# A change to a kernel

A Trainium2 kernel in raw Bass. Each change is traced through the code before it is run; then its result is given, and at the end why.

## The inputs

From the reference program:

~~~python
kernel_name = 'mk_seq_preln_d2_jaxref_r8_5f078e'
~~~

The reference program's inputs, by name, type and shape:

~~~text
L0_attn_x: float32 [4, 1024, 128]
L0_attn_Wq: float32 [1024, 128]
L0_attn_Wk: float32 [1024, 128]
L0_attn_Wv: float32 [1024, 128]
L0_attn_Wo: float32 [128, 1024]
L0_ffn_gate_w: float32 [8, 128]
L0_ffn_gate_b: float32 [8]
L0_ffn_expert_bias: float32 [8]
L0_ffn_w1: float32 [8, 128, 512]
L0_ffn_b1: float32 [8, 512]
L0_ffn_w2: float32 [8, 512, 128]
L0_ffn_b2: float32 [8, 128]
L1_attn_wq: float32 [128, 128]
L1_attn_w_down: float32 [128, 64]
L1_attn_wk_up: float32 [64, 128]
L1_attn_wv_up: float32 [64, 128]
L1_attn_wo: float32 [128, 128]
L1_ffn_gate_w: float32 [8, 128]
L1_ffn_w1: float32 [8, 128, 352]
L1_ffn_w2: float32 [8, 352, 128]
L1_ffn_w3: float32 [8, 128, 352]
L1_ffn_sw1: float32 [128, 192]
L1_ffn_sw2: float32 [192, 128]
L1_ffn_sw3: float32 [128, 192]
~~~

## The kernel

This version passes the check below. Parts that the changes do not touch are left out, as marked.

~~~python
from contextlib import ExitStack
import concourse.bass as bass
from concourse import mybir
ACT = mybir.ActivationFunctionType
ALU = mybir.AluOpType
AX_X = mybir.AxisListType.X
F32 = mybir.dt.float32
F32R = mybir.dt.float32r
BF16 = mybir.dt.bfloat16
I32 = mybir.dt.int32
U32 = mybir.dt.uint32
P = 128
D = 128
BATCH, SEQ = 4, 1024
TILES = SEQ // P
TOKENS = BATCH * SEQ
ALL_TILES = TOKENS // P
HALF = 512
LN_EPS = 1e-5
def ge(eng, sem, value):
    if isinstance(value, int) and value <= 0:
        return
    eng.wait_ge(sem, value)
def of(dram, index):
    if isinstance(index, int):
        return dram[index]
    names = "abcde"[:len(dram.shape) - 1]
    rest = " ".join(names[1:])
    return dram[bass.ds(index, 1)].rearrange(f"z {' '.join(names)} -> (z {names[0]}) {rest}")
# ... lines 30 to 32 left out
    def scope(self, ctx):
        return Kit(self.nc, ctx, self.passed)
    def sb(self, name, shape, dt=F32):
        return self.ctx.enter_context(self.nc.sbuf_tensor(name, shape, dt))
    def ps(self, name, shape, dt=F32):
        return self.ctx.enter_context(self.nc.psum_tensor(name, shape, dt))
    def ge_apart(self, eng, sem, value):
        ge(eng, sem, value)
        if not isinstance(value, int):
            eng.sem_inc(self.passed, 1)
# ... lines 43 to 62 left out
        self.nc, self.kit = nc, kit
# ... lines 64 to 98 left out
        shape = [P, TILES, D]
        rows = self.xflat[:, bass.ds(b * SEQ, SEQ)].rearrange("p (t d) -> p t d", d=D)
# ... lines 101 to 116 left out
        turned = [k.ps(f"{tag}_turned{i}", [P, SEQ]) for i in range(2)]
        turn_done, xt_done, high_done, low_done = (sem(f"{tag}_{n}") for n in ("turn", "xt", "high", "low"))
        stored = [sem(f"{tag}_stored{i}") for i in range(2)]
# ... lines 120 to 174 left out
    chunks, at = [], 0
    for half in range(2):
# ... lines 177 to 183 left out
CHUNKS, P_COLS = chunk_plan()
NCH = len(CHUNKS)
GROUPS = [(0, 4), (4, 6), (6, 8), (8, 12)]
DIAGONAL_GROUPS = (0, 3)
def attention0(nc, kit, sem, x, xt_dram, w_dram, ones, scale, clamp):
    PAIRS = w_dram.shape[0]
    UNITS = BATCH * PAIRS
# ... lines 191 to 193 left out
    with ExitStack() as ctx:
# ... lines 195 to 204 left out
        q_st = [k.sb(f"a0_q{i}", [P, 2, SEQ], F32R) for i in range(2)]
# ... lines 206 to 208 left out
        prob = [k.sb(f"a0_p{i}", [P, P_COLS]) for i in range(2)]
        part = k.sb("a0_part", [P, 2, SEQ])
# ... lines 211 to 213 left out
        ot = k.sb("a0_ot", [P, SEQ])
        score_ps = k.ps("a0_score", [P, 2, 2, HALF])
        out_ps = k.ps("a0_out", [P, 2, HALF])
        misc = k.ps("a0_misc", [P, 2, HALF])
# ... lines 218 to 228 left out
        scored, tanh_done, exp_done, masked = (sem(f"a0_{n}") for n in ("scored", "tanh", "exp", "masked"))
# ... lines 230 to 233 left out
        out_evac = [sem(f"a0_out_evac{i}") for i in range(2)]
# ... lines 235 to 242 left out
        def exists(u):
            return not isinstance(u, int) or 0 <= u < UNITS
# ... lines 245 to 248 left out
        def load_unit(sp, n, p):
            if not exists(n):
                return
            kit.ge_apart(sp, w_split, n - 1)
            sp.dma_start(w[p][:], of(w_dram, n & (PAIRS - 1))[:, 0:2, :]).then_inc(w_loaded[p], 16)
# ... lines 254 to 304 left out
        def pool_step(pool, u, p):
            for g in DIAGONAL_GROUPS:
                if exists(u):
                    kit.ge_apart(pool, exp_done, u * len(GROUPS) + g + 1)
                    for i in range(*GROUPS[g]):
                        blk = chunk_of(prob[p], i, (0, P))
                        last = nc.gpsimd.affine_select(out=blk, in_=blk, compare_op=ALU.is_ge, fill=0.0, base=0,
                                                       pattern=[[0, 2], [1, P]], channel_multiplier=-1)
                    last.then_inc(masked, 1)
                if g == 0:
                    split_w(pool, u + 2, p)
# ... lines 316 to 364 left out
        def pe_scores(pe, u, p, i):
            half, j, width, _ = CHUNKS[i]
            q0 = half * HALF + HALF - width
            if i == 0:
                pe.wait_ge(stacked, (u + 1) * (16 * STACK_DMAS))
            ge(pe, tanh_done, u * NCH + i - 1)
            for h in range(2):
                for st in (kh_st, kl_st):
                    last = nc.tensor.matmul(score_ps[:, i % 2, h, 0:width], st[p][:, h, j * P:(j + 1) * P],
                                            q_st[p][:, h, q0:q0 + width], start=st is kh_st, stop=st is kl_st)
            last.then_inc(scored, 1)
# ... lines 376 to 553 left out
        def steps(eng, step):
            for u in range(-1, 4):
                step(eng, u, u % 2)
            looped = (UNITS - 5) // 2
            with eng.Fori(0, looped) as it:
                for par in range(2):
                    step(eng, it * 2 + (4 + par), par)
            for u in range(4 + 2 * looped, UNITS + 2):
                step(eng, u, u % 2)
        with nc.Block() as block:
# ... lines 564 to 581 left out
            def _(dve):
                nc.vector.memset(spread[:].bitcast(F32), 0.0).then_inc(spread_made, 1)
                dve.wait_ge(spread_made, 1)
                for half in range(2):
                    for h in range(2):
                        row = 32 * (2 * half + h)
                        nc.vector.memset(spread[row:row + 1, half, h * DH:(h + 1) * DH].bitcast(F32), 1.0)\
                            .then_inc(spread_made, 1)
                steps(dve, dve_step)
PAGE = 32
# ... lines 592 to 598 stand in the diff
        k = kit.scope(ctx)
        L = wdown_dram.shape[1]
# ... lines 601 to 603 left out
        wv = k.sb("p1_wv", [L, P])
        rope = k.sb("p1_rope", [P, 2, SEQ])
# ... lines 606 to 613 stand in the diff
        lat_ps = k.ps("p1_lat_ps", [L, SEQ])
        v_ps = k.ps("p1_v_ps", [P, SEQ])
# ... lines 616 to 622 stand in the diff
            def _(sp):
                for dst, src in ((wq, wq_dram), (wd, wdown_dram), (wk, wk_dram), (wv, wv_dram), (rope, rope_dram)):
                    sp.dma_start(dst[:], src).then_inc(w_loaded, 16)
                sp.sem_inc(part_free, 1)
                sp.sem_inc(plain_done, 1)
                sp.dma_start(xt[:, 0:SEQ], xt_dram[0, 0]).then_inc(x_loaded, 16)
                with sp.Fori(0, BATCH) as b:
                    kit.ge_apart(sp, plain_done, b * 2 + 1)
                    kit.ge_apart(sp, x_loaded, b * 16 + 16)
                    nxt = b + 1
                    sp.dma_start(xt[:, bass.ds((nxt & 1) * SEQ, SEQ)], of(xt_dram, nxt & (BATCH - 1))[0])\
# ... lines 634 to 644 stand in the diff
                        sp.dma_start(dst[q], vp[:, :, q * QUAD:(q + 1) * QUAD, :]).then_inc(stored, 16)
                    sp.wait_ge(stored, b * (16 * (2 * PARTS + QUADS)) + 16 * (2 * PARTS + QUADS))
                    sp.sem_inc(part_free, 1)
                sp.wait_ge(x_loaded, 16 * (BATCH + 1))
            @block.tensor
            def _(pe):
                pe.wait_ge(w_loaded, 16 * 5)
                with pe.Fori(0, BATCH) as b:
# ... lines 653 to 655 left out
                    for half in range(2):
                        mm = nc.tensor.matmul(lat_ps[:, half * HALF:(half + 1) * HALF], wd[:], x_cols(half),
# ... lines 658 to 675 left out
            def _(act):
                act.wait_ge(v_set, 2)
                act.sem_inc(v_done, 1)
                act.sem_inc(v_out, 1)
                act.sem_inc(hi_done, 1)
                with act.Fori(0, BATCH) as b:
                    act.wait_ge(lat_done, b + 1)
                    act.wait_ge(v_done, b + 1)
                    nc.scalar.copy(lat[:], lat_ps[:]).then_inc(lat_out, 1)
                    act.wait_ge(part_free, b + 1)
# ... lines 686 to 693 stand in the diff
            @block.vector
            def _(dve):
                nc.vector.memset(vp[:], 0.0).then_inc(v_set, 1)
                dve.wait_ge(v_set, 1)
                nc.vector.memset(vp[:, :, :, DH1:DH1 + 1], 1.0).then_inc(v_set, 1)
                dve.wait_ge(w_loaded, 16 * 5)
                dve.sem_inc(sin_done, 1)
                dve.sem_inc(lo_done, 1)
                with dve.Fori(0, BATCH) as b:
                    for i in range(2):
                        n = b * 2 + i
                        dve.wait_ge(plain_done, n + 2)
                        dve.wait_ge(lo_done, n + 1)
                        dve.wait_ge(hi_done, n + 1)
                        nc.vector.tensor_tensor(t_cos[:], plain[:], rope[:, 0, :], ALU.mult).then_inc(cos_done, 1)
                        nc.vector.tensor_tensor(t_sin[:], partner[:], rope[:, 1, :], ALU.mult).then_inc(sin_done, 1)
                        dve.wait_ge(cos_done, n + 1)
# ... lines 711 to 836 stand in the diff
            for s in range(SLOTS):
# ... lines 838 to 901 stand in the diff
            for s in range(SLOTS):
                result[s] = []
                for kind, arg, last in by_slot[s]:
                    result[s].append((kind, arg, last, first + at, at))
                    at += 1
            return result
# ... lines 908 to 978 stand in the diff
            for u in (-1, 0):
                plain(u)
            looped = (UNITS - BUFS) // BUFS
            with eng.Fori(0, looped) as it:
                for i in range(BUFS):
                    step(eng, it * BUFS + (1 + i), (1 + i) % BUFS, lambda k, i=i: it + (1 + i + k) // BUFS)
            for u in range(1 + looped * BUFS, UNITS + 1):
                plain(u)
# ... lines 987 to 1006 stand in the diff
            @block.tensor
            def _(pe):
# ... lines 1009 to 1026 stand in the diff
        wo = k.sb("po_wo", [P, D])
        turned = k.sb("po_turned", [P, SEQ])
        turned_ps = k.ps("po_turned_ps", [P, SEQ])
# ... lines 1030 to 1038 stand in the diff
                sp.dma_start(wo[:], wo_dram).then_inc(w_loaded, 16)
            @block.tensor
            def _(pe):
                pe.wait_ge(w_loaded, 16)
                with pe.Fori(0, BATCH) as b:
                    pe.wait_ge(staged, b + 1)
                    for t in range(TILES):
                        mm = nc.tensor.transpose(turned_ps[:, t * P:(t + 1) * P], here[:, t * P:(t + 1) * P], ident[:])
# ... lines 1047 to 1049 left out
                    for t in range(TILES):
                        mm = nc.tensor.matmul(y_ps[:, t * P:(t + 1) * P], turned[:, t * P:(t + 1) * P], wo[:],
                                              start=True, stop=True)
                    mm.then_inc(y_done, 1)
            @block.scalar
            def _(act):
                with act.Fori(0, BATCH) as b:
                    act.wait_ge(turn_done, b + 1)
# ... lines 1058 to 1069 stand in the diff
def norm_and_gate(nc, kit, sem, tag, x, ident, eps, gate_dram, bias_dram, xn_all, xt_all, logits, sp_work,
                  pool_work, dve_work):
    E = gate_dram.shape[1]
    with ExitStack() as ctx:
# ... lines 1074 to 1079 left out
        turned = [k.ps(f"{tag}_turned{i}", [P, SEQ]) for i in range(2)]
# ... lines 1081 to 1158 left out
def route(nc, kit, sem, tag, logits, choices, starts_dram, rows_of, weights, tile_expert):
    E = logits.shape[2]
# ... lines 1161 to 1165 left out
        shape, wide_shape = [P, ALL_TILES, E], [P, ENTRIES, E]
        m = [k.sb(f"{tag}_m{i}", [P, ALL_TILES]) for i in range(2)]
        at_max = k.sb(f"{tag}_at_max", shape)
        first = k.sb(f"{tag}_first", [P, ALL_TILES])
        number = k.sb(f"{tag}_number", [P, 1, E])
        one = k.sb(f"{tag}_one", wide_shape)
        left = k.sb(f"{tag}_left", shape)
# ... lines 1173 to 1177 left out
        row = k.sb(f"{tag}_row", [P, ENTRIES])
# ... lines 1179 to 1186 left out
        step, exp_done, exp_in, made = (sem(f"{tag}_{n}") for n in ("step", "exp", "exp_in", "made"))
# ... lines 1188 to 1288 left out
    number = xn_all[:, :, D]
# ... lines 1290 to 1303 left out
    N = x_rows.shape[0]
# ... lines 1305 to 1318 left out
        turned = [k.ps(f"{tag}_turned{i}", [P, HALF]) for i in range(2)]
# ... lines 1320 to 1323 left out
        stored = [sem(f"{tag}_stored{i}") for i in range(XS)]
# ... lines 1325 to 1329 left out
        def exists(u):
            return not isinstance(u, int) or 0 <= u < N
# ... lines 1332 to 1338 left out
        def pool_step(pool, u, q):
            m, r = u - 1, (q - 1) % XS
            if exists(m):
                kit.ge_apart(pool, y_out, m + 1)
                kit.ge_apart(pool, entry_done, m + 1)
                nc.gpsimd.indirect_dma_start(
                    out=y_entries, out_offset=bass.IndirectOffsetOnAxis(ap=entry[r][:], axis=0),
                    in_=ys[r][:], in_offset=None).then_inc(stored[r], 16)
# ... lines 1347 to 1432 left out
        def steps(eng, step):
            for u in range(-1, START):
                step(eng, u, u % XS)
            looped = (N - AHEAD - START) // XS
            with eng.Fori(0, looped) as it:
                for i in range(XS):
                    step(eng, it * XS + (START + i), (START + i) % XS)
            for u in range(START + XS * looped, N + 1):
                step(eng, u, u % XS)
# ... lines 1442 to 1462 left out
    RING = 4
# ... lines 1464 to 1467 left out
        added, stored = sem(f"{tag}_added"), sem(f"{tag}_stored")
        per_part = 1 if weights is None else 2
        parts = [(b, c) for b in range(BATCH) for c in range(choices)]
# ... lines 1471 to 1500 left out
    ROWS, NC = w2_dram.shape[:2]
# ... lines 1502 to 1582 left out
    N = tiles_of_rows(1, E)
# ... lines 1584 to 1626 left out
def ffn1(nc, kit, sem, x, ident, eps, gate_dram, starts_dram, numbers_dram, wa_dram, wb_dram, sw1_dram, sw3_dram, sw2_dram,
         out):
    E = gate_dram.shape[1]
    N = tiles_of_rows(2, E)
    x_rows = nc.dram_tensor("f1_x_rows", [N, P, D + 1], F32).ap()
# ... lines 1632 to 1677 left out
def transformer_kernel(nc, x_in, l0_attn_w, gate0, gate0_bias, starts0, numbers0, wa_0, wb_0,
# ... lines 1679 to 1681 left out
    with ExitStack() as ctx:
        kit = Kit(nc, ctx, ctx.enter_context(nc.semaphore("passed")))
        def in_stage(stage, *args):
            taken = []
            def sem(name):
                taken.append(nc.alloc_semaphore(name=name))
                return taken[-1]
            stage(nc, kit, sem, *args)
            nc.clear_and_free_semaphores(taken)
            nc.all_engine_barrier()
        x = kit.sb("x", [P, ALL_TILES, D])
        ident = kit.sb("ident", [P, P])
        ones = kit.sb("ones", [P, 32])
# ... lines 1695 to 1701 stand in the diff
        in_stage(attention0, x, xt0, l0_attn_w, ones, DH0 ** -0.5, CLAMP)
        in_stage(ffn0, x, ident, eps, gate0, gate0_bias, starts0, numbers0, wa_0, wb_0)
# ... lines 1704 to 1711 stand in the diff
    import numpy as np
    theta = 10000.0
    inverse = 1.0 / theta ** (np.arange(0, DH1, 2, dtype=np.float32) / DH1)
    angle = np.outer(np.arange(SEQ, dtype=np.float32), inverse)
    table = np.empty((D, 2, SEQ), np.float32)
    for d in range(D):
        pair = d % DH1 // 2
# ... lines 1719 to 1721 left out
def kernel(L0_attn_x, L0_attn_Wq, L0_attn_Wk, L0_attn_Wv, L0_attn_Wo, L0_ffn_gate_w, L0_ffn_gate_b,
# ... lines 1723 to 1776 left out
    for name, array in laid_out.items():
        array = np.ascontiguousarray(array)
        arrays[f"in_{name}"] = array
        args.append(nc.dram_tensor(f"in_{name}", array.shape, mybir.dt.from_np(array.dtype), kind="ExternalInput").ap())
# ... lines 1781 to 1784 left out
~~~

## The check

Each version is built for the chip and then run in the instruction-level simulator with its race detector on. The run must end, and the outputs must be finite and agree with the reference within bounds. A version can fail by a data race, a semaphore race, a deadlock, NaN or inf, wrong values, a read of memory that it has not written, or a refusal by the build. The simulator fills memory that was never written with NaN and refuses most reads of bytes that still belong to an earlier tile. The race detector takes semaphore waits and drains, with what follows from them, as order. Queue order serves between TensorE's matmuls and transposes, except in the row-tile case below; on another engine it does not order a compute instruction's write after an earlier compute instruction's read, whatever the distance. It also counts as data races, when nothing orders them, two engines on one PSUM bank and 32-partition quadrant, reads included; two matmuls from different row tiles of one tiling mode into one bank and quadrant; and two Pool instructions in which different Q7 cores both read or both write the same 16 partitions, the cores being counted from each operand's start partition. A wait on an engine's compute instruction covers its earlier compute instructions. Most reads of SBUF or PSUM bytes last written under another tensor's name are refused, padding included.

## Change 1, to the kernel above

~~~diff
--- before.py
+++ after.py
@@ -592,7 +592,7 @@
 HEADS1, DH1 = 16, 8
 QUAD = 4
 QUADS = HEADS1 // QUAD
-PARTS = 3
+PARTS = 2
 V_COLS = 32
 def project1(nc, kit, sem, ident, xt_dram, wq_dram, wdown_dram, wk_dram, wv_dram, rope_dram, parts_dram, v_dram):
     with ExitStack() as ctx:
@@ -606,8 +606,7 @@
         xt = k.sb("p1_xt", [P, 2 * SEQ])
         lat = k.sb("p1_lat", [L, SEQ])
         t_cos, t_sin = k.sb("p1_tcos", [P, SEQ]), k.sb("p1_tsin", [P, SEQ])
-        rest = k.sb("p1_rest", [P, SEQ])
-        part = [k.sb(f"p1_part{i}", [P, PARTS, SEQ], BF16) for i in range(2)]
+        part = [k.sb(f"p1_part{i}", [P, PARTS, SEQ], F32R) for i in range(2)]
         vp = k.sb("p1_v", [P, TILES, HEADS1, V_COLS])
         plain = k.ps("p1_plain", [P, SEQ])
         partner = k.ps("p1_partner", [P, SEQ])
@@ -616,7 +615,7 @@
         w_loaded, x_loaded, v_set = sem("p1_w_loaded"), sem("p1_x_loaded"), sem("p1_v_set")
         lat_done, lat_out, v_done, v_out = (sem(f"p1_{n}") for n in ("lat_done", "lat_out", "v_done", "v_out"))
         plain_done, cos_done, sin_done, rot_done = (sem(f"p1_{n}") for n in ("plain", "cos", "sin", "rot"))
-        hi_done, rest_done, mid_done, lo_done = (sem(f"p1_{n}") for n in ("hi", "rest", "mid", "lo"))
+        hi_done, lo_done = (sem(f"p1_{n}") for n in ("hi", "lo"))
         stored, x_free, part_free, v_free = (sem(f"p1_{n}") for n in ("stored", "x_free", "part_free", "v_free"))
         with nc.Block() as block:
             @block.sync
@@ -634,11 +633,10 @@
                         .then_inc(x_loaded, 16)
                     for i in range(2):
                         sp.wait_ge(hi_done, b * 2 + i + 2)
-                        sp.wait_ge(mid_done, b * 2 + i + 1)
                         kit.ge_apart(sp, lo_done, b * 2 + i + 2)
                         for a in range(PARTS):
                             dst = of(parts_dram, b)[i * PARTS + a]
-                            sp.dma_start(dst, part[i][:, a, :]).then_inc(stored, 16)
+                            sp.dma_start(dst, part[i][:, a, :].bitcast(F32)).then_inc(stored, 16)
                     sp.wait_ge(v_out, b + 2)
                     dst = of(v_dram, b)
                     for q in range(QUADS):
@@ -686,8 +684,6 @@
                     for i in range(2):
                         act.wait_ge(rot_done, b * 2 + i + 1)
                         nc.scalar.copy(part[i][:, 0, :], t_cos[:]).then_inc(hi_done, 1)
-                        act.wait_ge(rest_done, b * 2 + i + 1)
-                        nc.scalar.copy(part[i][:, 1, :], rest[:]).then_inc(mid_done, 1)
                     act.wait_ge(v_done, b + 2)
                     nc.scalar.copy(vp[:, :, :, 0:DH1], v_ps[:].rearrange("p (t h d) -> p t h d", t=TILES, d=DH1))\
                         .then_inc(v_out, 1)
@@ -711,126 +707,143 @@
                         dve.wait_ge(sin_done, n + 2)
                         nc.vector.tensor_tensor(t_cos[:], t_cos[:], t_sin[:], ALU.add).then_inc(rot_done, 1)
                         dve.wait_ge(hi_done, n + 2)
-                        nc.vector.tensor_tensor(rest[:], t_cos[:], part[i][:, 0, :], ALU.subtract)\
-                            .then_inc(rest_done, 1)
-                        dve.wait_ge(mid_done, n + 1)
-                        nc.vector.tensor_tensor(part[i][:, 2, :], rest[:], part[i][:, 1, :], ALU.subtract)\
+                        nc.vector.tensor_tensor(part[i][:, 1, :], t_cos[:], part[i][:, 0, :].bitcast(F32), ALU.subtract)\
                             .then_inc(lo_done, 1)
-def attention1(nc, kit, sem, ident, parts_dram, v_dram, out, scale):
+def attention1(nc, kit, sem, parts_dram, v_dram, out, ident, scale):
     UNITS = BATCH * QUADS
-    ROWS = PARTS * PARTS * DH1
+    PAIRS_H = QUAD // 2
+    PRODUCTS = PARTS * PARTS * DH1
+    MASKS = TILES * (P // PAGE - 1)
+    ROWS = PRODUCTS + MASKS
     ROWS_M = ROWS + PARTS
+    BASE = P // 2
     SLOTS = 2 * NCH
-    RING = 6
-    PV_LAG = 2
+    RING = 8
+    ROUNDS = NCH // 2
+    BUFS = 3
+    WIDE, NARROW = 0, 1
     MAX_SLOTS = 15
-    PIECES = [(h, t, c, c * HALF, min(HALF, (t + 1) * P - c * HALF))
-              for h in range(QUAD) for t in range(TILES) for c in range(2) if (t + 1) * P > c * HALF]
-    EARLY = len(PIECES) // QUAD
-    BUFS = 3
-    BANKS = 3
+    wide_jobs = [("head pair", hp, t, c) for t, c in ((3, 0), (4, 0), (5, 0), (6, 0), (7, 0), (7, 1))
+                 for hp in range(PAIRS_H)] + [("all heads", None, t, c) for t, c in ((1, 0), (5, 1))]
+    narrow_jobs = [job for t, c in ((0, 0), (4, 1))
+                   for job in [("parity", h2, t, c) for h2 in range(2)]
+                   + [("head", (h2, hp), t + 2, c) for h2 in range(2) for hp in range(PAIRS_H)]]
+    W, N = iter(wide_jobs), iter(narrow_jobs)
+    early_jobs = [next(W if k == "w" else N) for k in "nwwnwwnn"]
+    rest_jobs = [next(W if k == "w" else N) for k in "wnwnwnwnwwnwnwnwnw"]
+    assert len(early_jobs) + len(rest_jobs) == len(wide_jobs) + len(narrow_jobs)
+    def region_of(kind, arg):
+        return WIDE if kind == "max" and arg[1] in ("head pair", "all heads") else NARROW
+    def keys_of(t, c):
+        return min(HALF, (t + 1) * P - c * HALF)
     with ExitStack() as ctx:
         k = kit.scope(ctx)
-        q_st = [k.sb(f"a1_q{i}", [P, QUAD, SEQ], BF16) for i in range(BUFS)]
-        k_st = [k.sb(f"a1_k{i}", [P, QUAD, SEQ], BF16) for i in range(BUFS)]
+        q_st = [k.sb(f"a1_q{i}", [P, PAIRS_H, SEQ], F32R) for i in range(BUFS)]
+        k_st = [k.sb(f"a1_k{i}", [P, PAIRS_H, SEQ], F32R) for i in range(BUFS)]
         v_st = [k.sb(f"a1_v{i}", [P, TILES, QUAD, V_COLS]) for i in range(BUFS)]
         prob = [k.sb(f"a1_p{i}", [P, 2, HALF]) for i in range(RING)]
-        identb = k.sb("a1_identb", [P, P], BF16)
-        page_mask = k.sb("a1_page_mask", [P, P], BF16)
-        mx = [[k.sb(f"a1_mx{i}_{c}", [P, QUAD, TILES]) for c in range(2)] for i in range(BUFS)]
-        ones_rows = k.sb("a1_ones_rows", [PARTS, QUAD, SEQ], BF16)
+        page_q = k.sb("a1_page_q", [MASKS, 1, SEQ])
+        page_k = k.sb("a1_page_k", [MASKS, 1, SEQ])
+        ones_rows = k.sb("a1_ones_rows", [PARTS, PAIRS_H, SEQ])
+        mx = [k.sb(f"a1_mx{i}", [P, 2, 2, PAIRS_H, TILES]) for i in range(BUFS)]
         neg = k.sb("a1_neg", [QUAD * TILES, P])
-        neg_rest = k.sb("a1_neg_rest", [QUAD * TILES, P])
-        neg_part = k.sb("a1_neg_part", [QUAD * TILES, PARTS, P], BF16)
+        neg_part = k.sb("a1_neg_part", [QUAD * TILES, PARTS, P], F32R)
         ot = k.sb("a1_ot", [P, 2, HALF])
         rs = k.sb("a1_rs", [P, TILES // 2, QUAD])
         score_ps = k.ps("a1_score", [P, 2, 2, HALF])
         out_ps = k.ps("a1_out", [P, HALF])
-        misc = k.ps("a1_misc", [P, BANKS, HALF])
+        wide_ps = k.ps("a1_wide", [P, 2, HALF])
+        narrow_ps = k.ps("a1_narrow", [P, HALF])
         st_loaded = [sem(f"a1_st_loaded{i}") for i in range(BUFS)]
-        masks_made, ones_made, ones_loaded = (sem(f"a1_{n}") for n in ("masks_made", "ones_made", "ones_loaded"))
-        cleared = [sem(f"a1_cleared{i}") for i in range(BUFS)]
+        pages_made, ones_made = sem("a1_pages_made"), sem("a1_ones_made")
+        fixed_loaded = [sem(f"a1_fixed_loaded{i}") for i in range(BUFS)]
+        FIXED = 16 * (4 + 2)
         ready, free = sem("a1_misc_ready"), sem("a1_misc_free")
-        combined, neg_done, hi_done, rest_done, mid_done, lo_done = \
-            (sem(f"a1_{n}") for n in ("combined", "neg", "neg_hi", "neg_rest", "neg_mid", "neg_lo"))
+        combined, neg_done, hi_done, lo_done = (sem(f"a1_{n}") for n in ("combined", "neg", "neg_hi", "neg_lo"))
         m_stacked = sem("a1_m_stacked")
-        scored, exp_done, masked = (sem(f"a1_{n}") for n in ("scored", "exp", "masked"))
-        pv_chunks = sem("a1_pv_chunks")
-        HALF_END = [1 + max(i for i, c in enumerate(CHUNKS) if c[0] == half) for half in range(2)]
+        scored, exp_done = sem("a1_scored"), sem("a1_exp")
+        pv_pairs = sem("a1_pv_pairs")
+        HALF_END = [2, ROUNDS]
         out_evac = [sem(f"a1_out_evac{i}") for i in range(2)]
         rs_done = sem("a1_rs")
-        ST_DMAS = 2 * PARTS * PARTS + 1
-        DIAG = [i for i, (half, j, _, _) in enumerate(CHUNKS) if j // (TILES // 2) == half]
+        ST_DMAS = 4 * PARTS + 1
+        M_DMAS = 2 * PARTS
         def exists(u):
             return not isinstance(u, int) or 0 <= u < UNITS
+        def rows_of_head(st, h2, rows):
+            return st[BASE * h2:BASE * h2 + rows]
         def uses(u):
             by_slot = {s: [] for s in range(SLOTS)}
+            first = isinstance(u, int) and u == -1
+            todo = []
             if exists(u + 1):
-                left = PIECES if isinstance(u, int) and u == -1 else PIECES[EARLY:]
-                for n, piece in enumerate(left):
-                    by_slot[n * MAX_SLOTS // len(left)].append(("max", (1, *piece), n == len(left) - 1))
-                by_slot[MAX_SLOTS + 2].append(("turn_max", None, None))
-            if exists(u + 2):
-                for n, piece in enumerate(PIECES[:EARLY]):
-                    by_slot[MAX_SLOTS + n * (SLOTS - MAX_SLOTS) // EARLY].append(("max", (2, *piece), False))
+                jobs = (early_jobs if first else []) + rest_jobs
+                todo = [("max", (1, *job), n == len(jobs) - 1) for n, job in enumerate(jobs)]
             if exists(u - 1):
-                by_slot[9].append(("turn_out", 1, None))
+                todo.insert(min(9, len(todo)), ("turn_out", 1, None))
+            for n, use in enumerate(todo):
+                slot = n * MAX_SLOTS // len(todo)
+                by_slot[max(slot, 6) if use[0] == "turn_out" else slot].append(use)
+            todo = [("max", (2, *job), False) for job in early_jobs] if exists(u + 2) else []
+            if exists(u + 1):
+                todo.insert(min(2, len(todo)), ("turn_max", None, None))
             if exists(u):
-                by_slot[15].append(("turn_out", 0, None))
-            n = sum(map(len, by_slot.values()))
-            return by_slot, n
-        FULL = len(PIECES) + 3
-        def bank_of(u, at):
-            short = FULL - uses(u)[1] if isinstance(u, int) and u < 1 else 0
-            return (at + short) % BANKS
+                todo.insert(min(6, len(todo)), ("turn_out", 0, None))
+            for n, use in enumerate(todo):
+                by_slot[MAX_SLOTS + n * (SLOTS - MAX_SLOTS) // len(todo)].append(use)
+            return by_slot
+        def in_order(u):
+            return [use for s, of_slot in sorted(uses(u).items()) for use in of_slot]
+        STEADY = in_order(UNITS // 2)
+        FULL = len(STEADY)
         def before(u):
             if isinstance(u, int):
-                return sum(uses(s)[1] for s in range(-1, u))
+                return sum(len(in_order(s)) for s in range(-1, u))
             return before(1) + (u - 1) * FULL
-        def wait_prob(eng, m, i, hp):
-            if i in DIAG:
-                eng.wait_ge(masked, m * (2 * len(DIAG)) + 2 * DIAG.index(i) + hp + 1)
+        def back_to_same_region(u, at):
+            if isinstance(u, int):
+                lists = [use for s in range(-1, u + 1) for use in in_order(s)]
+                at += before(u)
             else:
-                eng.wait_ge(exp_done, m * SLOTS + 2 * i + hp + 1)
-        def load_unit(sp, n, b3, d3):
+                lists, at = STEADY + STEADY, at + FULL
+            regions = [region_of(kind, arg) for kind, arg, _ in lists]
+            for back in range(1, at + 1):
+                if regions[at - back] == regions[at]:
+                    return back
+            return None
+        def load_unit(sp, n, b3):
             if not exists(n):
                 return
-            kit.ge_apart(sp, pv_chunks, (n - BUFS + 1) * NCH)
+            kit.ge_apart(sp, pv_pairs, (n - BUFS + 1) * ROUNDS)
             batch, quad = (n >> 2) & (BATCH - 1), n & (QUADS - 1)
             src = of(parts_dram, batch)
             for which, st in ((0, q_st), (1, k_st)):
+                rows = [of(src[which * PARTS + part].rearrange("(g hp h2 d) t -> g h2 d hp t", g=QUADS, hp=PAIRS_H, h2=2),
+                           quad) for part in range(PARTS)]
                 for a in range(PARTS):
-                    row0 = a * (PARTS * DH1)
                     for b in range(PARTS):
                         part = a if which == 0 else b
-                        rows = src[which * PARTS + part].rearrange("(g h d) t -> g d h t", g=QUADS, h=QUAD)
-                        sp.dma_start(st[b3][row0 + b * DH1:row0 + (b + 1) * DH1, :, :], of(rows, quad))\
-                            .then_inc(st_loaded[b3], 16)
+                        for h2 in range(2):
+                            row0 = BASE * h2 + (a * PARTS + b) * DH1
+                            sp.dma_start(st[b3][row0:row0 + DH1, :, :].bitcast(F32), rows[part][h2])\
+                                .then_inc(st_loaded[b3], 16)
             sp.dma_start(v_st[b3][:], of(of(v_dram, batch), quad)).then_inc(st_loaded[b3], 16)
         def sp_step(sp, u, b3, d3):
             if not (isinstance(u, int) and u == -1):
-                load_unit(sp, u + 2, (b3 + 2) % BUFS, d3(2))
+                load_unit(sp, u + 2, (b3 + 2) % BUFS)
             n, bn = u + 1, (b3 + 1) % BUFS
             if exists(n):
-                for a, done in enumerate((hi_done, mid_done, lo_done)):
+                for a, done in enumerate((hi_done, lo_done)):
                     sp.wait_ge(done, n + 1)
-                    row = q_st[bn][ROWS + a:ROWS + a + 1, :, :].rearrange("o h (t c) -> o (h t) c", c=P)
-                    sp.dma_start(row, neg_part[:, a, :]).then_inc(m_stacked, 16)
-        def pool_step(pool, u, b3, d3):
-            if not exists(u):
-                return
-            for i in DIAG:
-                for hp in range(2):
-                    slot = 2 * i + hp
-                    kit.ge_apart(pool, exp_done, u * SLOTS + slot + 1)
-                    blk = prob[slot % RING][:, :, 0:P].rearrange("p h (g q) -> p h g q", q=PAGE)
-                    nc.gpsimd.affine_select(out=blk, in_=blk, compare_op=ALU.is_ge, fill=0.0, base=PAGE - 1,
-                                            pattern=[[0, 2], [PAGE, P // PAGE], [0, PAGE]], channel_multiplier=-1)\
-                        .then_inc(masked, 1)
+                    for h2 in range(2):
+                        row = BASE * h2 + ROWS + a
+                        sp.dma_start(q_st[bn][row:row + 1, :, :].bitcast(F32).rearrange("o hp (t c) -> o (hp t) c", c=P),
+                                     neg_part[h2 * (PAIRS_H * TILES):(h2 + 1) * (PAIRS_H * TILES), a, :].bitcast(F32))\
+                            .then_inc(m_stacked, 16)
         def act_out(act, m, half):
             if not exists(m):
                 return
-            act.wait_ge(pv_chunks, m * NCH + HALF_END[half])
+            act.wait_ge(pv_pairs, m * ROUNDS + HALF_END[half])
             ge(act, rs_done, m * 2 + half)
             nc.scalar.copy(ot[:, half, :], out_ps[:]).then_inc(out_evac[half], 1)
         def act_step(act, u, b3, d3):
@@ -838,64 +851,76 @@
                 i = s // 2
                 if exists(u):
                     width = CHUNKS[i][2]
-                    ge(act, pv_chunks, u * NCH + (s // 2 - RING // 2 + 1))
+                    if s % 4 == 0:
+                        ge(act, pv_pairs, u * ROUNDS + (s // 4 - RING // 4 + 1))
                     act.wait_ge(scored, u * SLOTS + s + 1)
                     nc.scalar.activation(prob[s % RING][:, :, 0:width], score_ps[:, s % 2, :, 0:width], ACT.Exp,
                                          scale=scale).then_inc(exp_done, 1)
-                if s == 2:
+                if s == 4:
                     act_out(act, u - 1, 1)
-                if s == 10:
+                if s == 12:
                     act_out(act, u, 0)
-        def pe_scores(pe, u, b3, s, h2):
+        def pe_scores(pe, u, b3, s):
             i, hp = s // 2, s % 2
             half, j, width, _ = CHUNKS[i]
             q0 = half * HALF + HALF - width
-            if s == 0 and h2 == 0:
-                pe.wait_ge(m_stacked, u * (16 * PARTS) + 16 * PARTS)
-            if h2 == 0:
-                ge(pe, exp_done, u * SLOTS + s - 1)
-            h = 2 * hp + h2
-            mm = nc.tensor.matmul(score_ps[:, s % 2, h2, 0:width], k_st[b3][:, h, j * P:(j + 1) * P],
-                                  q_st[b3][:, h, q0:q0 + width], start=True, stop=True)
-            if h2 == 1:
-                mm.then_inc(scored, 1)
-        def pe_pv(pe, m, b3, i):
-            half, j, width, _ = CHUNKS[i]
-            wait_prob(pe, m, i, 0)
-            wait_prob(pe, m, i, 1)
-            if j == 0:
-                ge(pe, out_evac[1 - half], m + half)
-            last_j = max(c[1] for c in CHUNKS if c[0] == half)
-            for h in range(QUAD):
-                slot = (2 * i + h // 2) % RING
-                mm = nc.tensor.matmul(out_ps[h * V_COLS:(h + 1) * V_COLS, HALF - width:HALF],
-                                      v_st[b3][:, j, h, :], prob[slot][:, h % 2, 0:width],
-                                      start=j == 0, stop=j == last_j)
-            mm.then_inc(pv_chunks, 1)
+            if s == 0:
+                pe.wait_ge(m_stacked, u * (16 * M_DMAS) + 16 * M_DMAS)
+            ge(pe, exp_done, u * SLOTS + s - 1)
+            for h2 in range(2):
+                mm = nc.tensor.matmul(score_ps[:, s % 2, h2, 0:width],
+                                      rows_of_head(k_st[b3], h2, ROWS_M)[:, hp, j * P:(j + 1) * P],
+                                      rows_of_head(q_st[b3], h2, ROWS_M)[:, hp, q0:q0 + width], start=True, stop=True)
+            mm.then_inc(scored, 1)
+        def pe_pv(pe, m, b3, pair):
+            pe.wait_ge(exp_done, m * SLOTS + 4 * pair + 4)
+            for i in (2 * pair, 2 * pair + 1):
+                half, j, width, _ = CHUNKS[i]
+                if j == 0:
+                    ge(pe, out_evac[1 - half], m + half)
+                last_j = max(c[1] for c in CHUNKS if c[0] == half)
+                for h in range(QUAD):
+                    slot = (2 * i + h // 2) % RING
+                    mm = nc.tensor.matmul(out_ps[h * V_COLS:(h + 1) * V_COLS, HALF - width:HALF],
+                                          v_st[b3][:, j, h, :], prob[slot][:, h % 2, 0:width],
+                                          start=j == 0, stop=j == last_j)
+            mm.then_inc(pv_pairs, 1)
         def pe_use(pe, u, b3, kind, arg, number, at):
-            bank = bank_of(u, at)
-            ge(pe, free, number if isinstance(u, int) and at < BANKS else number - (BANKS - 1))
+            back = back_to_same_region(u, at)
+            if back is not None:
+                ge(pe, free, number - (back - 1))
             if kind == "max":
-                ahead, h, t, c, key0, keys = arg
+                ahead, shape, which, t, c = arg
                 bn = (b3 + ahead) % BUFS
-                diagonal = key0 + keys == (t + 1) * P
-                mm = nc.tensor.matmul(misc[:, bank, 0:keys], q_st[bn][0:ROWS, h, t * P:(t + 1) * P],
-                                      k_st[bn][0:ROWS, h, key0:key0 + keys], start=True, stop=not diagonal)
-                if diagonal:
-                    mm = nc.tensor.matmul(misc[:, bank, keys - P:keys], identb[:], page_mask[:],
-                                          start=False, stop=True)
+                keys = keys_of(t, c)
+                def piece(to, h2, hp):
+                    return nc.tensor.matmul(to, rows_of_head(q_st[bn], h2, ROWS)[:, hp, t * P:(t + 1) * P],
+                                            rows_of_head(k_st[bn], h2, ROWS)[:, hp, c * HALF:c * HALF + keys],
+                                            start=True, stop=True)
+                if shape == "head pair":
+                    for h2 in range(2):
+                        mm = piece(wide_ps[:, h2, 0:keys], h2, which)
+                elif shape == "all heads":
+                    for hp in range(PAIRS_H):
+                        for h2 in range(2):
+                            mm = piece(wide_ps[:, h2, hp * keys:(hp + 1) * keys], h2, hp)
+                elif shape == "parity":
+                    for hp in range(PAIRS_H):
+                        mm = piece(narrow_ps[:, hp * keys:(hp + 1) * keys], which, hp)
+                else:
+                    mm = piece(narrow_ps[:, 0:keys], *which)
             elif kind == "turn_max":
                 pe.wait_ge(combined, u + 2)
-                mm = nc.tensor.transpose(misc[0:QUAD * TILES, bank, 0:P], mx[(b3 + 1) % BUFS][0][:].rearrange("p h t -> p (h t)"),
-                                         ident[:])
+                mm = nc.tensor.transpose(narrow_ps[0:QUAD * TILES, 0:P],
+                                         mx[(b3 + 1) % BUFS][:, 0].rearrange("p a b t -> p (a b t)"), ident[:])
             else:
                 m = u if arg == 0 else u - 1
                 pe.wait_ge(out_evac[arg], m + 1)
                 for t in range(TILES // 2):
-                    mm = nc.tensor.transpose(misc[:, bank, t * P:(t + 1) * P], ot[:, arg, t * P:(t + 1) * P], ident[:])
+                    mm = nc.tensor.transpose(narrow_ps[:, t * P:(t + 1) * P], ot[:, arg, t * P:(t + 1) * P], ident[:])
             mm.then_inc(ready, 1)
         def numbered(u):
-            by_slot, _ = uses(u)
+            by_slot = uses(u)
             first = before(u)
             at = 0
             result = {}
@@ -908,71 +933,69 @@
         def pe_step(pe, u, b3, d3):
             numb = numbered(u)
             if isinstance(u, int) and u == -1:
-                pe.wait_ge(masks_made, 2 + P // PAGE - 1)
-            if isinstance(u, int) and u == -1:
+                pe.wait_ge(fixed_loaded[0], FIXED)
                 pe.wait_ge(st_loaded[0], 16 * ST_DMAS)
             for s in range(SLOTS):
                 if s == MAX_SLOTS and exists(u + 2):
+                    if isinstance(u, int) and u < BUFS - 2:
+                        pe.wait_ge(fixed_loaded[u + 2], FIXED)
                     pe.wait_ge(st_loaded[(b3 + 2) % BUFS], d3(2) * (16 * ST_DMAS) + 16 * ST_DMAS)
-                todo = numb[s][:]
-                for h2 in range(2):
-                    if todo:
-                        kind, arg, last, number, at = todo.pop(0)
-                        pe_use(pe, u, b3, kind, arg, number, at)
-                    if exists(u):
-                        pe_scores(pe, u, b3, s, h2)
-                if s % 2 == 0:
-                    i = s // 2 - PV_LAG
-                    m, c, bm = (u, i, b3) if i >= 0 else (u - 1, NCH + i, (b3 - 1) % BUFS)
+                for kind, arg, last, number, at in numb[s]:
+                    pe_use(pe, u, b3, kind, arg, number, at)
+                if exists(u):
+                    pe_scores(pe, u, b3, s)
+                if s % 4 == 3:
+                    pair = s // 4 - 1
+                    m, c, bm = (u, pair, b3) if pair >= 0 else (u - 1, ROUNDS - 1, (b3 - 1) % BUFS)
                     if exists(m):
                         pe_pv(pe, m, bm, c)
-                for kind, arg, last, number, at in todo:
-                    pe_use(pe, u, b3, kind, arg, number, at)
-        def dve_use(dve, u, b3, kind, arg, last, number, at):
-            bank = bank_of(u, at)
+        def dve_use(dve, u, b3, kind, arg, last, number):
             dve.wait_ge(ready, number + 1)
             n = u + 1
             if kind == "max":
-                ahead, h, t, c, key0, keys = arg
+                ahead, shape, which, t, c = arg
                 m = mx[(b3 + ahead) % BUFS]
-                nc.vector.tensor_reduce(m[c][:, h, t:t + 1], misc[:, bank, 0:keys], AX_X, ALU.max).then_inc(free, 1)
+                keys = keys_of(t, c)
+                if shape == "head pair":
+                    to, frm = m[:, c, :, which, t], wide_ps[:, :, 0:keys]
+                elif shape == "all heads":
+                    to, frm = m[:, c, :, :, t], wide_ps[:].rearrange("p a (b k) -> p a b k", b=PAIRS_H)
+                elif shape == "parity":
+                    to, frm = m[:, c, which, :, t], narrow_ps[:, 0:PAIRS_H * keys].rearrange("p (b k) -> p b k", b=PAIRS_H)
+                else:
+                    to, frm = m[:, c, which[0], which[1], t:t + 1], narrow_ps[:, 0:keys]
+                nc.vector.tensor_reduce(to, frm, AX_X, ALU.max).then_inc(free, 1)
                 if last:
                     dve.wait_ge(free, number + 1)
                     upper = slice(TILES // 2, TILES)
-                    nc.vector.tensor_tensor(m[0][:, :, upper], m[0][:, :, upper], m[1][:, :, upper], ALU.max)\
+                    nc.vector.tensor_tensor(m[:, 0, :, :, upper], m[:, 0, :, :, upper], m[:, 1, :, :, upper], ALU.max)\
                         .then_inc(combined, 1)
             elif kind == "turn_max":
-                ge(dve, m_stacked, n * (16 * PARTS))
-                nc.vector.tensor_scalar(neg[:], misc[0:QUAD * TILES, bank, 0:P], -1.0, None, ALU.mult)\
-                    .then_inc(free, 1)
+                ge(dve, m_stacked, n * (16 * M_DMAS))
+                nc.vector.tensor_scalar(neg[:], narrow_ps[0:QUAD * TILES, 0:P], -1.0, None, ALU.mult).then_inc(free, 1)
                 dve.wait_ge(free, number + 1)
                 nc.vector.tensor_copy(neg_part[:, 0, :], neg[:]).then_inc(hi_done, 1)
                 dve.wait_ge(hi_done, n + 1)
-                nc.vector.tensor_tensor(neg_rest[:], neg[:], neg_part[:, 0, :], ALU.subtract).then_inc(rest_done, 1)
-                dve.wait_ge(rest_done, n + 1)
-                nc.vector.tensor_copy(neg_part[:, 1, :], neg_rest[:]).then_inc(mid_done, 1)
-                dve.wait_ge(mid_done, n + 1)
-                nc.vector.tensor_tensor(neg_part[:, 2, :], neg_rest[:], neg_part[:, 1, :], ALU.subtract)\
+                nc.vector.tensor_tensor(neg_part[:, 1, :], neg[:], neg_part[:, 0, :].bitcast(F32), ALU.subtract)\
                     .then_inc(lo_done, 1)
             else:
                 m = u if arg == 0 else u - 1
                 order = m * 2 + arg
-                turned = misc[:, bank, :].rearrange("p (t h c) -> p t h c", t=TILES // 2, h=QUAD)
+                turned = narrow_ps[:].rearrange("p (t h c) -> p t h c", t=TILES // 2, h=QUAD)
                 ge(dve, free, number)
                 nc.vector.reciprocal(rs[:], turned[:, :, :, DH1]).then_inc(rs_done, 1)
                 dve.wait_ge(rs_done, order + 2)
-                col0 = (m & (QUADS - 1)) * (QUAD * DH1)
-                to = out[:].rearrange("p t c -> p (t c)")
-                for t in range(TILES // 2):
-                    rows = to[:, bass.ds(((m >> 2) & (BATCH - 1)) * SEQ + (arg * (TILES // 2) + t) * P + col0, QUAD * DH1)]
-                    ins = nc.vector.tensor_tensor(rows.rearrange("p (h d) -> p h d", d=DH1), turned[:, t, :, 0:DH1],
-                                                  rs[:, t, :].unsqueeze(2).to_broadcast([P, QUAD, DH1]), ALU.mult)
-                ins.then_inc(free, 1)
+                to = out[:].rearrange("p q t c -> p (q t c)")
+                tile = (m & (QUADS - 1)) * ALL_TILES + ((m >> 2) & (BATCH - 1)) * TILES + arg * (TILES // 2)
+                rows = to[:, bass.ds(tile * (QUAD * DH1), (TILES // 2) * QUAD * DH1)]
+                nc.vector.tensor_tensor(rows.rearrange("p (t h d) -> p t h d", t=TILES // 2, d=DH1), turned[:, :, :, 0:DH1],
+                                        rs[:].unsqueeze(3).to_broadcast([P, TILES // 2, QUAD, DH1]), ALU.mult)\
+                    .then_inc(free, 1)
         def dve_step(dve, u, b3, d3):
             numb = numbered(u)
             for s in range(SLOTS):
                 for kind, arg, last, number, at in numb[s]:
-                    dve_use(dve, u, b3, kind, arg, last, number, at)
+                    dve_use(dve, u, b3, kind, arg, last, number)
         def steps(eng, step):
             def plain(u):
                 step(eng, u, u % BUFS, lambda k: (u + k) // BUFS)
@@ -987,20 +1010,40 @@
         with nc.Block() as block:
             @block.sync
             def _(sp):
+                for i in range(2):
+                    load_unit(sp, i, i)
                 sp.wait_ge(ones_made, 1)
+                sp.wait_ge(pages_made, 7)
                 for i in range(BUFS):
-                    sp.wait_ge(cleared[i], 2)
-                    sp.dma_start(k_st[i][ROWS:ROWS + PARTS, :, :], ones_rows[:]).then_inc(ones_loaded, 16)
-                    if i < 2:
-                        load_unit(sp, i, i, None)
-                sp.wait_ge(ones_loaded, 16 * BUFS)
+                    for h2 in range(2):
+                        row = BASE * h2 + PRODUCTS
+                        for st, page in ((q_st[i], page_q), (k_st[i], page_k)):
+                            sp.dma_start(st[row:row + MASKS, :, :].bitcast(F32), page[:].to_broadcast([MASKS, PAIRS_H, SEQ]))\
+                                .then_inc(fixed_loaded[i], 16)
+                        row = BASE * h2 + ROWS
+                        sp.dma_start(k_st[i][row:row + PARTS, :, :].bitcast(F32), ones_rows[:])\
+                            .then_inc(fixed_loaded[i], 16)
                 steps(sp, sp_step)
             @block.gpsimd
             def _(pool):
-                for i in range(1, BUFS):
-                    for st in (q_st[i], k_st[i]):
-                        nc.gpsimd.memset(st[:].bitcast(F32), 0.0).then_inc(cleared[i], 1)
-                steps(pool, pool_step)
+                LATER = P // PAGE - 1
+                by_page = [[LATER, TILES], [1, P // PAGE], [0, PAGE]]
+                q_view, k_view = (page[:, 0, :].rearrange("m (t g c) -> m t g c", t=TILES, c=PAGE)
+                                  for page in (page_q, page_k))
+                nc.gpsimd.memset(page_q[:], 0.0).then_inc(pages_made, 1)
+                nc.gpsimd.memset(page_k[:], 1.0).then_inc(pages_made, 1)
+                pool.wait_ge(pages_made, 2)
+                nc.gpsimd.affine_select(out=q_view, in_=q_view, compare_op=ALU.not_equal, fill=NEGATIVE, base=0,
+                                        pattern=by_page, channel_multiplier=-1).then_inc(pages_made, 1)
+                nc.gpsimd.affine_select(out=k_view, in_=k_view, compare_op=ALU.is_ge, fill=0.0, base=-1,
+                                        pattern=by_page, channel_multiplier=-1).then_inc(pages_made, 1)
+                pool.wait_ge(pages_made, 4)
+                nc.gpsimd.memset(q_view[:, :, LATER, :], 0.0).then_inc(pages_made, 1)
+                nc.gpsimd.affine_select(out=k_view, in_=k_view, compare_op=ALU.is_ge, fill=0.0, base=0,
+                                        pattern=[[-LATER, TILES], [0, P // PAGE], [0, PAGE]], channel_multiplier=1)\
+                    .then_inc(pages_made, 1)
+                pool.wait_ge(pages_made, 6)
+                pool.sem_inc(pages_made, 1)
             @block.scalar
             def _(act):
                 steps(act, act_step)
@@ -1009,18 +1052,10 @@
                 steps(pe, pe_step)
             @block.vector
             def _(dve):
-                for st in (q_st[0], k_st[0]):
-                    nc.vector.memset(st[64:P, :, :].bitcast(F32), 0.0).then_inc(cleared[0], 1)
                 nc.vector.memset(ones_rows[:], 1.0).then_inc(ones_made, 1)
-                nc.vector.tensor_copy(identb[:], ident[:]).then_inc(masks_made, 1)
-                nc.vector.memset(page_mask[:], 0.0).then_inc(masks_made, 1)
-                dve.wait_ge(masks_made, 2)
-                for g in range(P // PAGE - 1):
-                    nc.vector.memset(page_mask[g * PAGE:(g + 1) * PAGE, (g + 1) * PAGE:], NEGATIVE)\
-                        .then_inc(masks_made, 1)
                 dve.sem_inc(rs_done, 1)
                 steps(dve, dve_step)
-NEGATIVE = -3e38
+NEGATIVE = -2.0 ** 73
 def project_out1(nc, kit, sem, ident, x, heads, wo_dram):
     with ExitStack() as ctx:
         k = kit.scope(ctx)
@@ -1030,9 +1065,9 @@
         y_ps = k.ps("po_y", [P, SEQ])
         w_loaded, turn_done, turn_out, y_done, added = (sem(f"po_{n}") for n in ("w", "turn", "turn_out", "y", "added"))
         staged = sem("po_staged")
-        hflat = heads[:].rearrange("p t c -> p (t c)")
         xflat = x[:].rearrange("p t d -> p (t d)")
         here = k.sb("po_here", [P, SEQ])
+        by_tile = here[:].rearrange("p (t q c) -> p q t c", t=TILES, q=QUADS)
         with nc.Block() as block:
             @block.sync
             def _(sp):
@@ -1058,12 +1093,12 @@
                     nc.scalar.copy(turned[:], turned_ps[:]).then_inc(turn_out, 1)
             @block.vector
             def _(dve):
-                nc.vector.tensor_copy(here[:], hflat[:, 0:SEQ]).then_inc(staged, 1)
+                nc.vector.tensor_copy(by_tile, heads[:, :, 0:TILES, :]).then_inc(staged, 1)
                 dve.sem_inc(added, 1)
                 with dve.Fori(0, BATCH) as b:
                     nxt = (b + 1) & (BATCH - 1)
                     dve.wait_ge(turn_done, b + 1)
-                    nc.vector.tensor_copy(here[:], hflat[:, bass.ds(nxt * SEQ, SEQ)]).then_inc(staged, 1)
+                    nc.vector.tensor_copy(by_tile, heads[:, :, bass.ds(nxt * TILES, TILES), :]).then_inc(staged, 1)
                     dve.wait_ge(y_done, b + 1)
                     rows = xflat[:, bass.ds(b * SEQ, SEQ)]
                     nc.vector.tensor_tensor(rows, rows, y_ps[:], ALU.add).then_inc(added, 1)
@@ -1695,7 +1730,7 @@
         eps = kit.sb("eps", [P, 1])
         xt0 = nc.dram_tensor("xt0", [BATCH, 3, P, SEQ], F32).ap()
         xt1 = nc.dram_tensor("xt1", [BATCH, 3, P, SEQ], F32).ap()
-        parts = nc.dram_tensor("qk_parts", [BATCH, 2 * PARTS, P, SEQ], BF16).ap()
+        parts = nc.dram_tensor("qk_parts", [BATCH, 2 * PARTS, P, SEQ], F32).ap()
         values = nc.dram_tensor("values", [BATCH, QUADS, P, TILES, QUAD, V_COLS], F32).ap()
         in_stage(load_residual, x_in, x, ident, ones, eps)
         in_stage(layernorm, "ln0", x, ident, eps, xt0)
@@ -1704,8 +1739,8 @@
         in_stage(layernorm, "ln1", x, ident, eps, xt1)
         in_stage(project1, ident, xt1, wq, w_down, wk_up, wv_up, rope, parts, values)
         with ExitStack() as heads_ctx:
-            heads = kit.scope(heads_ctx).sb("heads", [P, ALL_TILES, D])
-            in_stage(attention1, ident, parts, values, heads, DH1 ** -0.5)
+            heads = kit.scope(heads_ctx).sb("heads", [P, QUADS, ALL_TILES, QUAD * DH1])
+            in_stage(attention1, parts, values, heads, ident, DH1 ** -0.5)
             in_stage(project_out1, ident, x, heads, wo)
         in_stage(ffn1, x, ident, eps, gate1, starts1, numbers1, wa_1, wb_1, sw1, sw3, sw2, out)
 def _rope_constants():
~~~

### Trace

1. The diff, hunk by hunk.
 - Constants: `PARTS` 3 → 2.
 - project1: `part` becomes F32R with two planes; `rest` and the mid semaphores go; the store bitcasts to F32.
 - act and dve there: one copy and one subtract per `i`.
 - attention1 setup: F32R `q_st`/`k_st` with two head pairs, heads at partitions 0 and 64; mask rows; `wide_ps`, `narrow_ps`; `RING` 8; new counts `FIXED`, `ST_DMAS`, `M_DMAS`, `HALF_END`.
 - Helpers: job lists, `uses`, `back_to_same_region`, `load_unit`, `sp_step`, no `pool_step`.
 - act_step, pe_scores, pe_pv, pe_use, dve_use: new regions and counts.
 - Block: Pool builds page tables, SP copies them; `NEGATIVE` is -2^73.
 - project_out1 and top level: `heads` is `[P, QUADS, ALL_TILES, 32]`; `parts` is F32.

2. project1. Does the sequence lose a needed wait? `hi_done` starts at 1 by `sem_inc`, so `dve.wait_ge(hi_done, n + 2)` covers ACT's copy before `part[i][:, 0, :]` is read. The removed mid wait guarded only the removed plane. SP waits `hi_done` b*2+i+2 and `lo_done` b*2+i+2 before storing both planes. The block-end wait is 16*(2*2+4) = 128 per batch, and the DMAs are 4 + 4 = 8, so it is the full total.

3. Shapes. `PRODUCTS` = 2*2*8 = 32, `MASKS` = 8*3 = 24, `ROWS` = 56, `ROWS_M` = 58. The second head's rows are 64..121, within 128. Products fill 0..31, masks 32..55, max rows 56..57; rows 58..63 are not read by any matmul slice.

4. PSUM: score 4 banks, out 1, wide 2, narrow 1, eight in all. Can matmuls from row tiles 0 and 64 meet in one bank? The page on PSUM says such a pair collides.
 - Scores put h2 in bank `score_ps[:, s % 2, h2]`.
 - "head pair" and "all heads" put h2 in `wide_ps[:, h2]`.
 - "parity" fixes h2, and "head" is a single matmul.
 - Between uses of a region, `ge(pe, free, number - (back - 1))` asks that the use `back` earlier be drained: use k leaves `free` at k+1, and number-back+1 is exactly that. Each use raises `free` once, in DVE order.
 This place is ordered.

5. Job coverage. c=0 tiles: 3,4,5,6,7 by pair, 1 by all heads, 0 by parity, 2 by head. c=1: 7, 5, 4, 6. All needed `mx` cells are written before `combined`. The list strings hold w 4+10 = 14 and n 4+8 = 12, matching 12+2 and 2*(2+4). All heads at 256 keys gives 2*256 = 512 columns, one bank.

6. Masks. `page_q` is NEGATIVE where m = 3t+g, with the g=3 plane then zeroed. `page_k` keeps 1 where 3t+g > m and 3t <= m. For m = 3t'+g' that leaves t = t' and g > g'; t = t'-1, g = 3 gives 3t' > 3t'+g', which is false. So later pages of the same tile are masked, as the removed select did. Pool waits at 2, 4, 6 are totals at their points, and `sem_inc` gives the 7 that SP waits for.

7. Prob ring. `SLOTS` = 24, `ROUNDS` = 6. At s = 8 ACT waits `pv_pairs` >= 6u+1, which is pair 0, the last reader of slots 0..3. At s = 4 it waits 6u, pair 5 of the previous unit, issued by PE at s = 3. PE's score at s waits for exp s-2 and at s = 0 also for `m_stacked`, so no cycle appears in this ring. `act_out` at s = 12 waits pair 1, issued at s = 11; pair 2 then waits `out_evac[0]`.

8. DMA counts, one by one.
 - `FIXED` = 16*(4+2): per buffer, two h2 values, each q page, k page and ones: 6 DMAs. It matches.
 - `M_DMAS` = 2*PARTS = 4: two planes by two h2. It matches.
 - `ST_DMAS` = 4*PARTS+1 = 9. In `load_unit` the loops are `which` (2), `for a in range(PARTS)` (2), `for b in range(PARTS)` (2), `for h2 in range(2)` (2): 16 DMAs, each `.then_inc(st_loaded[b3], 16)`, plus the v load: 17. The value raised is 272 per unit.
 The old constant was 2*3*3+1 = 19 for 2*9+1 DMAs, so it was the full total. The new one is not.

9. Does anything else cover the missing eight DMAs? First trip: PE at u = -1 runs `pe.wait_ge(fixed_loaded[0], FIXED)` and `pe.wait_ge(st_loaded[0], 16 * ST_DMAS)`, that is 96 and 144. The fixed DMAs are issued on SP after unit 0's loads, but the Trainium skill's DMA page states that completion is not FIFO per issuing engine, so 96 on another semaphore does not prove all of them complete. SP has no wait between the loads and those issues that concerns `st_loaded`.

10. So 144 can be reached by various sets of the 17 unordered DMAs. That page also warns that with several DMAs sharing one semaphore, a wait on a partial total can pass before a given DMA has landed, since others' engine completions fill the count. The remaining increments, up to 272, are not ordered with the wait either.

11. Later trips. u = -1 at s = 15: `st_loaded[1]` with d3(2) = (-1+2)//3 = 0, wait 144, same state. u = 2: d3(2) = 1 on buffer 1, wait 288, while the earlier load alone gives 272; one more DMA suffices. Middle: d3 = 3 waits 576 against 272*3 = 816 already there, so it holds nothing. Last load, n = 15: 6*144 = 864 against 5*272 = 1360. Nothing hangs, because the waits are low.

12. What follows the wait on `st_loaded[2]` at u = 0, s = 15: the first max matmuls of unit 2 read `q_st[2][0:ROWS]` and `k_st[2][0:ROWS]`, written by unit 2's load DMAs, with no order for some of them. There it is a data race too, and with unlucky timing a read of unwritten rows.

13. Rest, briefly. `heads` offset: tile*(32) with tile = quad*32+batch*8+arg*4, length 128, inside the row; `by_tile` order t, q, c restores column q*32+h*8+d. The `neg` partition order h2, hp, t fits the row DMA. attention1's SBUF is about 115 KiB per partition.

14. Weighing. One fault: `ST_DMAS` is 9 where 17 DMAs are issued. It is met first at PE's wait of 144 on `st_loaded[0]`, before any matmul reads. That wait can be met by different increments on every schedule, so a semaphore race is the expected first report; the data race on `q_st`/`k_st` that follows from it is the second candidate.

Verdict before the run: it fails with a semaphore race (chance of passing: 4 in 100).

### Result

The version failed with a semaphore race.

~~~text
SemaphoreRace: PE (I-6744) waits for semaphore $101 a1_st_loaded0 >= 144, which can be met by SP (I-5709) (incremented it to 16), SP (I-5710) (incremented it to 32), SP (I-5711) (incremented it to 48), SP (I-5712) (incremented it to 64), SP (I-5713) (incremented it to 80), SP (I-5714) (incremented it to 96), SP (I-5715) (incremented it to 112), SP (I-5716) (incremented it to 128), SP (I-5717) (incremented it to 144) and also by SP (I-5717) (incremented it to 144), SP (I-5718) (incremented it to 160), SP (I-5719) (incremented it to 176), SP (I-5720) (incremented it to 192), SP (I-5721) (incremented it to 208), SP (I-5722) (incremented it to 224), SP (I-5723) (incremented it to 240), SP (I-5724) (incremented it to 256), SP (I-5725) (incremented it to 272): on hardware the wait may pass after either.
~~~

## Trying a fix

Step 8 found this fault. The message's PE wait on `a1_st_loaded0 >= 144` is `16 * ST_DMAS` with `ST_DMAS` 9, while I-5709 to I-5725 are 17 DMAs raising 272. The constant must be `4 * PARTS * PARTS + 1`; `FIXED` and `M_DMAS` already match their loops.

~~~diff
--- before.py
+++ after.py
@@ -767,5 +767,5 @@
         out_evac = [sem(f"a1_out_evac{i}") for i in range(2)]
         rs_done = sem("a1_rs")
-        ST_DMAS = 4 * PARTS + 1
+        ST_DMAS = 4 * PARTS * PARTS + 1
         M_DMAS = 2 * PARTS
         def exists(u):
~~~

`ST_DMAS` becomes 17, so PE waits for 272 per load of a buffer, the full total, and the next load into it waits on `pv_pairs` of the earlier unit. The last wait, for unit 15, is 6 * 272 = 1632, which six loads reach, so no deadlock comes from the larger count. The risk is a second fault behind the first, in the masks, the new PSUM regions or the F32R values; the counts recounted there agree. Chance of passing: 84 in 100.

The patched version passed the check.

The pass confirms that waits at the full total of 17 DMAs per load end the semaphore race, and the race detector reports nothing behind it; the patched version was not run on a chip. The patch cures the fault. It keeps the whole change.

## Why change 1 failed

The deciding rule comes from the message: different increments must not be able to meet one wait. What protected these waits before the change was a constant equal to the number of DMAs issued per load. The next load into a buffer waits on `pv_pairs`, so it cannot fill the full count.

A chip would be harmed too: PE could read rows of `q_st` or `k_st` that have not landed. That is not run, but the Trainium skill's DMA page reports stale reads seen on trn2 from a count shared by DMAs in flight.

The trace in hindsight. The forecast before the first run was right. Step 8 decided it by its count, and steps 9 and 10 by showing that nothing orders the remaining increments with the wait; these hold. The data race of step 12 is a consequence of the same fault, not a second one, and the patched version does not report it. Since the patched version differs in one line, its pass settles in the simulator the doubts of steps 4, 6 and 7: row tiles in PSUM banks, page masks and the probability ring. The later trips of step 11 were not reported separately; their sums hold. The full `CHUNKS` plan stands on left-out lines, so step 7 leans on what the printed constants imply.

To carry over. When a change adds or splits a loop around DMAs that share one semaphore, recount the DMAs from the loops and compare 16 times that count with the waiting constant. While those DMAs can be in flight together, a wait below their full total proves of no particular one that it has landed.
